# A change to a kernel

A Trainium2 kernel in Tile for eight cores. Each change is traced through the code before it is run; then its result is given, and at the end why.

## The inputs

From the reference program:

~~~python
kernel_name = 'mk_adj_preln_d2_adj_r2_2acc98'
~~~

The reference program's inputs, by name, type and shape, before any split over the cores:

~~~text
x: bfloat16 [32, 256, 128]
adj: bfloat16 [256, 256]
L0_gnn_Wg0: bfloat16 [128, 128]
L0_gnn_bg0: bfloat16 [128]
L0_gnn_Wg1: bfloat16 [128, 128]
L0_gnn_bg1: bfloat16 [128]
L0_gnn_Wih: bfloat16 [4, 512, 128]
L0_gnn_Whh: bfloat16 [4, 512, 128]
L0_gnn_bih: bfloat16 [4, 512]
L0_gnn_bhh: bfloat16 [4, 512]
L1_gnn_Wc: bfloat16 [128, 128]
L1_gnn_bc: bfloat16 [128]
L1_gnn_g1: bfloat16 [128]
L1_gnn_be1: bfloat16 [128]
L1_gnn_Wq: bfloat16 [128, 128]
L1_gnn_Wk: bfloat16 [128, 128]
L1_gnn_Wv: bfloat16 [128, 128]
L1_gnn_Wo: bfloat16 [128, 128]
L1_gnn_bo: bfloat16 [128]
L1_gnn_g2: bfloat16 [128]
L1_gnn_be2: bfloat16 [128]
L1_gnn_W1: bfloat16 [128, 256]
L1_gnn_b1: bfloat16 [256]
L1_gnn_W2: bfloat16 [256, 128]
L1_gnn_b2: bfloat16 [128]
L1_gnn_g3: bfloat16 [128]
L1_gnn_be3: bfloat16 [128]
~~~

## The kernel

This version passes the check below.

~~~python
import concourse.bass as bass
from concourse import mybir
from concourse.masks import make_identity
F32 = mybir.dt.float32
BF = mybir.dt.bfloat16
ACT = mybir.ActivationFunctionType
OP = mybir.AluOpType
AX = mybir.AxisListType
EPS = 1e-5
GATE = [3, 0, 1, 2]
VECS = ["L0_gnn_bg0", "L0_gnn_bg1", "L1_gnn_bc", "L1_gnn_bo", "L1_gnn_b2", "L1_gnn_be2",
        "L1_gnn_g1", "L1_gnn_be1", "L1_gnn_g2", "L1_gnn_g3", "L1_gnn_be3"]
VI = {k.split("_")[-1]: i for i, k in enumerate(VECS)}
NV = len(VECS)
SAFE = 75.0 ** 2 * 32
def input_shard_spec():
    return {"x": (("core_a", "core_b", "hbm"), None, None)}
def kernel(tc, ins, outs):
    nc = tc.nc
    with tc.sbuf_pool(name="const", bufs=1) as cp, \
         tc.sbuf_pool(name="work", bufs=4) as wp, \
         tc.sbuf_pool(name="ls", bufs=8) as lp, \
         tc.psum_pool(name="psB", bufs=8) as pB:
        Kernel(nc, tc, ins, outs[0], cp, wp, lp, pB).run()
def flat(ap):
    n = len(ap.shape)
    if n == 2:
        return ap
    names = "abcd"[: n - 1]
    return ap.rearrange("p " + " ".join(names) + " -> p (" + " ".join(names) + ")")
class Kernel:
    def __init__(self, nc, tc, ins, out, cp, wp, lp, pB):
        self.nc, self.tc, self.ins, self.out = nc, tc, ins, out
        self.cp, self.wp, self.lp, self.pB = cp, wp, lp, pB
        self.W = {}
    def B(self, shape, dt=F32):
        return self.pB.tile(shape, dt, name="psb", tag="psb")
    def ev(self, eng, out, in_, relu=False):
        nc = self.nc
        if eng == "v":
            if relu:
                nc.vector.tensor_scalar(out, in_, 0.0, None, op0=OP.max)
            else:
                nc.vector.tensor_copy(out, in_)
        else:
            return nc.scalar.activation(out, in_, ACT.Relu if relu else ACT.Copy)
    def load(self):
        nc, ins, cp = self.nc, self.ins, self.cp
        self.x = cp.tile([128, 4, 2, 128], BF, name="x")
        xv = ins["x"].rearrange("b (p j) f -> p b j f", j=2)
        self.a2 = cp.tile([128, 2, 256], BF, name="a2")
        self.ident = cp.tile([128, 128], BF, name="ident")
        self.R = cp.tile([128, 128], BF, name="R")
        self.R0 = cp.tile([128, 128], BF, name="R0")
        self.lb = cp.tile([128, 4, 128], BF, name="lb")
        self.rsum = cp.tile([128, 256], BF, name="rsum")
        self.b1row = cp.tile([128, 256], BF, name="b1row")
        self.wih = cp.tile([128, 4, 4, 128], BF, name="wih")
        self.whh = cp.tile([128, 3, 4, 128], BF, name="whh")
        wv = ins["L0_gnn_Wih"].rearrange("w (l q) d -> l w q d", q=4)
        hv = ins["L0_gnn_Whh"].rearrange("w (l q) d -> l w q d", q=4)
        def mat(name, key, eng, shape=(128, 128)):
            t = cp.tile(list(shape), BF, name=name)
            eng.dma_start(out=t[:], in_=ins[key][:, :])
            self.W[name] = t
        def vec(n, eng, R):
            i = VI[n]
            eng.dma_start(out=R[i:i + 1, :], in_=ins[VECS[i]][:].unsqueeze(0))
        nc.sync.dma_start(out=self.x[:, 0], in_=xv[:, 0])
        nc.gpsimd.dma_start(out=self.a2[:], in_=ins["adj"].rearrange("(p j) s -> p j s", j=2))
        nc.scalar.dma_start(out=self.x[:, 1], in_=xv[:, 1])
        nc.sync.dma_start(out=self.x[:, 2:4], in_=xv[:, 2:4])
        make_identity(nc, self.ident[:])
        for t in (self.R0, self.lb, self.rsum, self.R, self.b1row):
            nc.vector.memset(t[:], 0.0)
        mat("wg0", "L0_gnn_Wg0", nc.scalar)
        vec("bg0", nc.gpsimd, self.R0)
        vec("bg1", nc.gpsimd, self.R0)
        mat("wg1", "L0_gnn_Wg1", nc.sync)
        nc.sync.dma_start(out=self.wih[:, 0], in_=wv[:, 0])
        nc.sync.dma_start(out=self.lb[0:4], in_=ins["L0_gnn_bih"].rearrange("w (g u) -> g w u", g=4))
        nc.sync.dma_start(out=self.lb[4:8], in_=ins["L0_gnn_bhh"].rearrange("w (g u) -> g w u", g=4))
        nc.sync.dma_start(out=self.wih[:, 1], in_=wv[:, 1])
        nc.sync.dma_start(out=self.whh[:, 0], in_=hv[:, 1])
        nc.sync.dma_start(out=self.wih[:, 2:4], in_=wv[:, 2:4])
        nc.sync.dma_start(out=self.whh[:, 1:3], in_=hv[:, 2:4])
        for n, k in [("wc", "Wc"), ("wq", "Wq"), ("wk", "Wk"), ("wv", "Wv"), ("wo", "Wo")]:
            mat(n, "L1_gnn_" + k, nc.sync)
        for v in list(VI)[2:]:
            vec(v, nc.sync, self.R)
        mat("w1", "L1_gnn_W1", nc.sync, (128, 256))
        self.w2 = cp.tile([128, 2, 128], BF, name="w2")
        nc.sync.dma_start(out=self.w2[:], in_=ins["L1_gnn_W2"].rearrange("(k p) f -> p k f", p=128))
        self.b1in = cp.tile([1, 256], BF, name="b1in")
        nc.sync.dma_start(out=self.b1in[:], in_=ins["L1_gnn_b1"][:].unsqueeze(0))
        self.mhalf = cp.tile([128, 8], F32, name="mhalf")
        nc.vector.memset(self.mhalf[:], -0.5)
        self.ones = cp.tile([128, 128], BF, name="ones")
        nc.vector.memset(self.ones[:], 1.0)
        self.sel = cp.tile([128, 4], BF, name="sel")
        nc.gpsimd.tensor_tensor(self.sel[:, 1:4], self.ident[:, 0:3], self.ident[:, 4:7], op=OP.add)
        nc.gpsimd.tensor_tensor(self.sel[:, 0:1], self.ident[:, 3:4], self.ident[:, 7:8], op=OP.add)
        self.selb = cp.tile([128, 1], BF, name="selb")
        nc.gpsimd.tensor_tensor(self.selb[:], self.ident[:, VI["b2"]:VI["b2"] + 1],
                                self.ident[:, VI["be2"]:VI["be2"] + 1], op=OP.add)
    def col(self, name):
        i = VI[name]
        return self.ident[:, i:i + 1]
    def bias_rows(self, dst, R, col):
        n = dst.shape[1]
        self.nc.tensor.matmul(dst, col.to_broadcast([128, 128]), R[:].unsqueeze(1).to_broadcast([128, n, 128]),
                              start=True, stop=False)
    def adj(self):
        nc, cp = self.nc, self.cp
        tp = self.B([128, 2, 2, 128], BF)
        for j in range(2):
            for jn in range(2):
                nc.tensor.transpose(tp[:, j, jn, :], self.a2[:, jn, j::2], self.ident[:])
        self.atp = cp.tile([128, 2, 256], BF, name="atp")
        self.atn = cp.tile([128, 2, 256], BF, name="atn")
        nc.scalar.activation(self.atp[:].rearrange("p j (a b) -> p j a b", a=2), tp[:], ACT.Copy)
        for j in range(2):
            nc.scalar.activation(self.atn[:, j].rearrange("p (b a) -> p a b", a=2), tp[:, j], ACT.Copy)
        rs = self.B([1, 256])
        for j in range(2):
            nc.tensor.matmul(rs[:], self.ones[:, 0:1], self.atp[:, j], start=(j == 0), stop=(j == 1))
        nc.scalar.activation(self.rsum[0:1, :], rs[:], ACT.Copy)
    def wtrans(self, src, name, eng):
        nc = self.nc
        ps = self.B([128, 4, 128], BF)
        for q in range(4):
            nc.tensor.transpose(ps[:, q], src[:, q], self.ident[:])
        t = self.cp.tile([128, 4, 128], BF, name=name)
        o = t[:].rearrange("d g (l q) -> d q g l", q=4)
        i = ps[:].rearrange("d q (g l) -> d q g l", g=4)
        self.ev(eng, o, i)
        return t
    def rsqrt(self, var, n):
        nc, wp = self.nc, self.wp
        ve = wp.tile([128, n, 1], F32, name="ve", tag="ve")
        nc.vector.tensor_scalar(ve[:], var, EPS, None, op0=OP.add)
        rstd = wp.tile([128, n, 1], F32, name="rstd", tag="rstd")
        nc.gpsimd.tensor_tensor(rstd[:], ve[:], self.mhalf[:, 0:n].unsqueeze(2), op=OP.pow)
        return rstd
    def stats(self, src, keep=None):
        nc, wp = self.nc, self.wp
        st = wp.tile([128, 2, 6], F32, name="st", tag="st")
        mv = keep if keep is not None else wp.tile([128, 2, 2], F32, name="mv", tag="mv")
        for i in range(2):
            nc.vector.bn_stats(st[:, i], src[:, i])
        for i in range(2):
            nc.vector.bn_aggr(mv[:, i], st[:, i])
        return mv, self.rsqrt(mv[:, :, 1:2], 2)
    def gcn(self, b):
        nc, cp, wp = self.nc, self.cp, self.wp
        mv0 = cp.tile([128, 2, 2], F32, name=f"mv0_{b}")
        mv, rstd = self.stats(self.x[:, b], mv0)
        yield
        xc = cp.tile([128, 2, 128], BF, name=f"xc{b}")
        for i in range(2):
            nc.vector.tensor_scalar(xc[:, i], self.x[:, b, i], mv[:, i, 0:1], None, op0=OP.subtract)
        h0 = wp.tile([128, 2, 128], BF, name="h0", tag="h0")
        nc.vector.scalar_tensor_tensor(h0[:], xc[:], 0.0, rstd[:].to_broadcast([128, 2, 128]), op0=OP.max, op1=OP.mult)
        yield
        G = self.B([128, 256])
        for j in range(2):
            nc.tensor.matmul(G[:], h0[:, j], self.atp[:, j], start=(j == 0), stop=(j == 1))
        gs = wp.tile([128, 256], BF, name="gs", tag="gs")
        self.ev("s", gs[:], G[:])
        yield
        H = self.B([128, 256])
        nc.tensor.matmul(H[:], self.R0[:], self.rsum[:], start=True, stop=False)
        nc.tensor.matmul(H[:], self.W["wg0"][:], gs[:], start=False, stop=True)
        h1 = wp.tile([128, 2, 128], BF, name="h1", tag="h1")
        self.ev("s", flat(h1[:]), H[:], relu=True)
        yield
        U = self.B([128, 2, 128])
        self.bias_rows(U[:], self.R0, self.col("bg1"))
        for j in range(2):
            nc.tensor.matmul(U[:, j], h1[:, j], self.W["wg1"][:], start=False, stop=(j == 1))
        us = wp.tile([128, 2, 128], BF, name="us", tag="us")
        self.ev("v", us[:], U[:])
        yield
        H2 = self.B([128, 256])
        for j in range(2):
            nc.tensor.matmul(H2[:], us[:, j], self.atn[:, j], start=(j == 0), stop=(j == 1))
        hs = cp.tile([128, 256], BF, name=f"hs{b}")
        self.ev("s", hs[:], H2[:], relu=True)
        self.gc[b] = (hs, xc, mv0)
        yield
    def gate_bias(self, dst, p, s0, ns, N):
        self.nc.tensor.matmul(dst, self.lb[:, p - 1], self.sel[:, s0:s0 + ns].unsqueeze(2).to_broadcast([128, ns, N]),
                              start=True, stop=False)
    def lstm_p1(self, hs):
        nc, lp = self.nc, self.lp
        W = self.wihT[0]
        io = self.B([128, 2, 256])
        gg = self.B([128, 1, 256])
        self.gate_bias(gg[:], 1, 3, 1, 256)
        nc.tensor.matmul(gg[:, 0], W[:, GATE[3]], hs[:], start=False, stop=True)
        self.gate_bias(io[:], 1, 0, 2, 256)
        for s in (1, 0):
            nc.tensor.matmul(io[:, s], W[:, GATE[s]], hs[:], start=False, stop=(s == 0))
        tg = lp.tile([128, 256], BF, name="tg1", tag="tg1")
        sg = lp.tile([128, 2, 256], BF, name="sg1", tag="sg1")
        nc.scalar.activation(tg[:], gg[:, 0], ACT.Tanh)
        nc.scalar.activation(sg[:], io[:], ACT.Sigmoid)
        c = lp.tile([128, 256], BF, name="c1", tag="c1")
        nc.vector.tensor_tensor(c[:], sg[:, 1], tg[:], op=OP.mult)
        tcn = lp.tile([128, 256], BF, name="tc1", tag="tc1")
        i = nc.scalar.activation(tcn[:], c[:], ACT.Tanh)
        nc.vector.tensor_tensor(hs[:], sg[:, 0], tcn[:], op=OP.mult)
        return i
    def lstm_step(self, hs, p, k, c, h):
        nc, lp = self.nc, self.lp
        N = 256 // p
        wi, wh = self.wihT[p - 1], self.whhT[p - 2]
        xk = hs[:, k:(N - 1) * p + k + 1:p]
        gt = self.B([128, 4, 128])
        ns = 2 if k == 0 else 3
        slots = [3, 1, 0] if k == 0 else [3, 1, 2, 0]
        NB = 64 if p == 4 else 128
        gt = gt[:, :, 0:NB]
        self.gate_bias(gt, p, 0, 4, NB)
        for s in slots:
            nc.tensor.matmul(gt[:, s, 0:N], wi[:, GATE[s]], xk, start=False, stop=(k == 0 and s == 0))
        if k > 0:
            for s in slots:
                nc.tensor.matmul(gt[:, s, 0:N], wh[:, GATE[s]], h[:], start=False, stop=(s == 0))
        sg = lp.tile([128, 3, N], BF, name="sg", tag=f"sg{p}")
        tg = lp.tile([128, N], BF, name="tg", tag=f"tg{p}")
        nc.scalar.activation(sg[:, 0:ns], gt[:, 0:ns, 0:N], ACT.Sigmoid)
        nc.scalar.activation(tg[:], gt[:, 3, 0:N], ACT.Tanh)
        cn = lp.tile([128, N], BF, name="c", tag=f"c{p}")
        if k == 0:
            nc.vector.tensor_tensor(cn[:], sg[:, 1], tg[:], op=OP.mult)
        else:
            u = lp.tile([128, N], BF, name="u", tag=f"u{p}")
            v = lp.tile([128, N], BF, name="v", tag=f"v{p}")
            nc.vector.tensor_tensor(v[:], sg[:, 2], c[:], op=OP.mult)
            nc.vector.tensor_tensor(u[:], sg[:, 1], tg[:], op=OP.mult)
            nc.vector.tensor_tensor(cn[:], u[:], v[:], op=OP.add)
        tcn = lp.tile([128, N], BF, name="tcn", tag=f"tcn{p}")
        i = nc.scalar.activation(tcn[:], cn[:], ACT.Tanh)
        if k == p - 1:
            nc.vector.tensor_tensor(xk, sg[:, 0], tcn[:], op=OP.mult)
            hn = None
        else:
            hn = lp.tile([128, N], BF, name="h", tag=f"h{p}")
            nc.vector.tensor_tensor(hn[:], sg[:, 0], tcn[:], op=OP.mult)
        return cn, hn, i
    def eig(self):
        nc, cp, wp = self.nc, self.cp, self.wp
        self.i2 = cp.tile([128, 2, 256], BF, name="i2")
        nc.gpsimd.memset(self.i2[:], 0.0)
        for j in range(2):
            nc.gpsimd.tensor_copy(self.i2[:, j, j * 128:(j + 1) * 128], self.ident[:])
        self.mask = cp.tile([128, 2, 256], BF, name="mask")
        nc.vector.tensor_scalar(self.mask[:], self.atp[:], 0.0, -1e9, op0=OP.is_le, op1=OP.mult)
        self.vaug = cp.tile([128, 4, 2, 4, 33], BF, name="vaug")
        nc.gpsimd.memset(self.vaug[:], 1.0)
        onesf = cp.tile([128, 128], F32, name="onesf")
        nc.gpsimd.memset(onesf[:], 1.0)
        a2p = self.a2[:].rearrange("p j (b a) -> p j a b", a=2)
        s2 = cp.tile([128, 2, 2, 128], BF, name="s2")
        for j in range(2):
            nc.gpsimd.tensor_tensor(s2[:, j], self.atp[:, j].rearrange("p (a b) -> p a b", a=2), a2p[:, j], op=OP.add)
        s2f = flat(s2[:])
        junk = wp.tile([128, 512], F32, name="junk", tag="junk")
        yield
        ss = cp.tile([128, 1], F32, name="ss")
        nc.scalar.activation(junk[:], s2f, ACT.Square, accum_out=ss[:])
        fp = self.B([128, 1])
        nc.tensor.matmul(fp[:], onesf[:], ss[:], start=True, stop=True)
        yield
        f2 = cp.tile([128, 1], F32, name="f2")
        nc.vector.tensor_scalar(f2[:], fp[:], 1e-30, None, op0=OP.max)
        rf = cp.tile([128, 1], F32, name="rf")
        nc.gpsimd.tensor_tensor(rf[:], f2[:], self.mhalf[:, 0:1], op=OP.pow)
        i2h = cp.tile([128, 512], BF, name="i2h")
        nc.gpsimd.tensor_scalar(i2h[:], flat(self.i2[:]), 0.5, 0.0, op0=OP.mult, op1=OP.add)
        yield
        Bm = cp.tile([128, 2, 256], BF, name="Bm0")
        nc.vector.scalar_tensor_tensor(flat(Bm[:]), s2f, rf[:], i2h[:], op0=OP.mult, op1=OP.add)
        for it in range(4):
            yield
            ps = self.B([128, 2, 256])
            for jn in range(2):
                for j in range(2):
                    nc.tensor.matmul(ps[:, jn], Bm[:, j, jn * 128:(jn + 1) * 128], Bm[:, j], start=(j == 0), stop=(j == 1))
            Bn = cp.tile([128, 2, 256], BF, name=f"Bm{it + 1}")
            self.ev("s" if it % 2 else "v", Bn[:], ps[:])
            Bm = Bn
        v = self.ones[:, 0:2]
        for it in range(4):
            yield
            ps = self.B([128, 2])
            for jn in range(2):
                for j in range(2):
                    nc.tensor.matmul(ps[:, jn:jn + 1], Bm[:, j, jn * 128:(jn + 1) * 128], v[:, j:j + 1], start=(j == 0), stop=(j == 1))
            vt = cp.tile([128, 2], BF, name=f"vt{it}")
            nc.vector.tensor_copy(vt[:], ps[:])
            v = vt
        yield
        ps = self.B([128, 2])
        for jn in range(2):
            for j in range(2):
                nc.tensor.matmul(ps[:, jn:jn + 1], self.atp[:, j, jn * 128:(jn + 1) * 128], v[:, j:j + 1], start=(j == 0), stop=(j == 1))
        yield
        pr = cp.tile([128, 2, 2], F32, name="pr")
        nc.vector.tensor_tensor(pr[:, 0], ps[:], v[:], op=OP.mult)
        nc.vector.tensor_tensor(pr[:, 1], v[:], v[:], op=OP.mult)
        dp = self.B([128, 2, 2])
        nc.tensor.matmul(flat(dp[:]), onesf[:], flat(pr[:]), start=True, stop=True)
        yield
        nd = cp.tile([128, 2, 1], F32, name="nd")
        nc.vector.tensor_reduce(nd[:], dp[:], axis=AX.X, op=OP.add)
        rd = cp.tile([128, 1], F32, name="rd")
        nc.vector.reciprocal(rd[:], nd[:, 1])
        lam = cp.tile([128, 1], F32, name="lam")
        nc.vector.tensor_tensor(lam[:], nd[:, 0], rd[:], op=OP.mult)
        nc.vector.tensor_scalar(lam[:], lam[:], 1e-8, 0.5, op0=OP.add, op1=OP.mult)
        yield
        sc = cp.tile([128, 1], F32, name="sc")
        nc.vector.reciprocal(sc[:], lam[:])
        self.lt = cp.tile([128, 2, 256], BF, name="lt")
        nc.vector.scalar_tensor_tensor(flat(self.lt[:]), flat(self.atp[:]), sc[:], flat(self.i2[:]),
                                       op0=OP.mult, op1=OP.subtract)
    def center(self, src, name):
        nc, cp = self.nc, self.cp
        m = cp.tile([128, 1], F32, name=name + "m")
        nc.vector.tensor_reduce(m[:], src, axis=AX.X, op=OP.add)
        nc.vector.tensor_scalar(m[:], m[:], 1.0 / 128, None, op0=OP.mult)
        t = cp.tile([128, 128], BF, name=name)
        nc.vector.tensor_scalar(t[:], src, m[:], None, op0=OP.subtract)
        return t
    def l1_consts(self):
        nc, cp = self.nc, self.cp
        ps = self.B([128, 128], BF)
        nc.tensor.transpose(ps[:], self.R[:], self.ident[:])
        self.cols = cp.tile([128, NV], F32, name="cols")
        nc.vector.tensor_copy(self.cols[:], ps[:, 0:NV])
        colb = cp.tile([128, NV], BF, name="colb")
        nc.vector.tensor_copy(colb[:], ps[:, 0:NV])
        yield
        ps = self.B([128, 2, 128])
        for i, n in enumerate(("g3", "be3")):
            nc.tensor.matmul(ps[:, i], self.col(n).to_broadcast([128, 128]), self.R[:], start=True, stop=True)
        self.g3be3 = cp.tile([128, 2, 128], BF, name="g3be3")
        self.ev("s", self.g3be3[:], ps[:])
        yield
        ps = self.B([1, 256])
        nc.tensor.matmul(ps[:], colb[:, VI["be2"]:VI["be2"] + 1], self.W["w1"][:], start=True, stop=True)
        nc.vector.tensor_tensor(self.b1row[0:1, :], ps[:], self.b1in[:], op=OP.add)
        g2c = self.cols[:, VI["g2"]:VI["g2"] + 1]
        self.w1g = cp.tile([128, 256], BF, name="w1g")
        nc.gpsimd.tensor_scalar(self.w1g[:], self.W["w1"][:], g2c, 0.0, op0=OP.mult, op1=OP.add)
        yield
        cm = cp.tile([128, 129], BF, name="cm")
        nc.gpsimd.tensor_scalar(cm[:, 0:128], self.ident[:], 1.0, -1.0 / 128, op0=OP.mult, op1=OP.add)
        nc.gpsimd.memset(cm[:, 128:129], 1.0 / 128)
        self.cm = cm
        self.dg2 = cp.tile([128, 128], BF, name="dg2")
        nc.gpsimd.tensor_scalar(self.dg2[:], cm[:, 0:128], g2c, 0.0, op0=OP.mult, op1=OP.add)
        yield
        self.Rc = self.center(self.R[:], "Rc")
        self.wcc = self.center(self.W["wc"][:], "wcc")
        yield
        self.woc = self.center(self.W["wo"][:], "woc")
        self.w2c = [self.center(self.w2[:, k], f"w2c{k}") for k in range(2)]
        self.hsel = cp.tile([128, 4], F32, name="hself")
        nc.vector.tensor_reduce(self.hsel[:], self.ident[:].rearrange("p (h d) -> p h d", h=4), axis=AX.X, op=OP.add)
        hb = cp.tile([128, 4], BF, name="hsel")
        nc.vector.tensor_copy(hb[:], self.hsel[:])
        self.hsel = hb
    def l1a(self, b):
        hs, xc, mv0 = self.gc[b]
        nc, cp, wp = self.nc, self.cp, self.wp
        hr = self.B([128, 2, 129])
        for j in range(2):
            nc.tensor.matmul(hr[:, j], hs[:, j::2], self.cm[:], start=True, stop=True)
        xr = wp.tile([128, 2, 128], BF, name="xr", tag="xr")
        nc.vector.tensor_tensor(xr[:], xc[:], hr[:, :, 0:128], op=OP.add)
        mt = wp.tile([128, 2, 1], F32, name="mt", tag="mt")
        nc.vector.tensor_tensor(mt[:], mv0[:, :, 0:1], hr[:, :, 128:129], op=OP.add)
        mv, rstd = self.stats(xr)
        yield
        hl = wp.tile([128, 2, 128], BF, name="hl", tag="hl")
        nc.vector.scalar_tensor_tensor(hl[:], xr[:], 0.0, rstd[:].to_broadcast([128, 2, 128]), op0=OP.max, op1=OP.mult)
        yield
        xe = cp.tile([128, 2, 128], BF, name=f"xe{b}")
        for j in range(2):
            nc.gpsimd.tensor_scalar(xe[:, j], xr[:, j], 1.0, mt[:, j], op0=OP.mult, op1=OP.add)
        nc.gpsimd.tensor_tensor(xe[:], xe[:], self.g3be3[:, 1:2].to_broadcast([128, 2, 128]), op=OP.add)
        yield
        X = self.B([128, 2, 128])
        for j in range(2):
            nc.tensor.matmul(flat(X[:]), hl[:, j], self.lt[:, j], start=(j == 0), stop=(j == 1))
        xp = wp.tile([128, 2, 128], BF, name="xp", tag="xp")
        self.ev("s", xp[:], X[:])
        yield
        Hc = self.B([128, 2, 128])
        self.bias_rows(Hc[:], self.Rc, self.col("bc"))
        for j in range(2):
            nc.tensor.matmul(Hc[:, j], xp[:, j], self.wcc[:], start=False, stop=(j == 1))
        mv, rstd = self.stats(Hc)
        yield
        t1 = wp.tile([128, 2, 128], BF, name="t1", tag="t1")
        nc.vector.tensor_tensor(t1[:], Hc[:], rstd[:].to_broadcast([128, 2, 128]), op=OP.mult)
        tph = self.B([128, 2, 128], BF)
        for j in range(2):
            nc.tensor.transpose(tph[:, j], hl[:, j], self.ident[:])
        yield
        tpt = self.B([128, 2, 128], BF)
        for j in range(2):
            nc.tensor.transpose(tpt[:, j], t1[:, j], self.ident[:])
        ra = wp.tile([128, 2, 128], BF, name="ra", tag="ra")
        nc.scalar.activation(ra[:], tpt[:], ACT.Relu, scale=self.cols[:, VI["g1"]:VI["g1"] + 1],
                             bias=self.cols[:, VI["be1"]:VI["be1"] + 1])
        x1T = cp.tile([128, 2, 128], BF, name=f"x1T{b}")
        nc.vector.tensor_tensor(x1T[:], ra[:], tph[:], op=OP.add)
        yield
        qk = self.B([128, 2, 256])
        nc.tensor.matmul(qk[:, 0], self.W["wq"][:], flat(x1T[:]), start=True, stop=True)
        nc.tensor.matmul(qk[:, 1], self.W["wk"][:], flat(x1T[:]), start=True, stop=True)
        qkT = cp.tile([128, 2, 256], BF, name=f"qkT{b}")
        self.ev("s", qkT[:], qk[:])
        yield
        ps = self.B([128, 2, 128])
        for j in range(2):
            nc.tensor.matmul(ps[:, j], x1T[:, j], self.W["wv"][:], start=True, stop=True)
        nc.vector.tensor_copy(self.vaug[:, b, :, :, 0:32], ps[:].rearrange("p j (h d) -> p j h d", h=4))
        yield
        sq = wp.tile([128, 2, 256], BF, name="sq", tag="sq")
        nc.gpsimd.tensor_tensor(sq[:], qkT[:], qkT[:], op=OP.mult)
        yield
        nm = self.B([128, 2, 2, 4])
        for i in range(2):
            for j in range(2):
                nc.tensor.matmul(nm[:, i, j], sq[:, i, j * 128:(j + 1) * 128], self.hsel[:], start=True, stop=True)
        nc.vector.tensor_reduce(self.nrm[:, :, b:b + 1], nm[:].rearrange("p i j h -> p i (j h)"), axis=AX.X, op=OP.max)
        self.la[b] = (x1T, qkT, xe)
        yield
    def scores(self, b, exact=False):
        nc, wp = self.nc, self.wp
        qkT = self.la[b][1]
        P = wp.tile([128, 4, 2, 256], BF, name="P", tag="P")
        if exact:
            nM = wp.tile([128, 2, 4, 1], BF, name="nM", tag="nM")
            mx = wp.tile([128, 2, 4, 1], F32, name="mx", tag="mx")
            mk = wp.tile([128, 2, 256], BF, name="mk", tag="mk")
            nc.vector.tensor_scalar(mk[:], self.a2[:], 0.0, -1e9, op0=OP.is_le, op1=OP.mult)
            for h in range(4):
                sl = slice(32 * h, 32 * h + 32)
                r = self.B([128, 2, 256])
                nc.tensor.matmul(flat(r[:]), self.ident[:], flat(mk[:]), start=True, stop=False)
                kn = qkT[sl, 1].rearrange("d (j p) -> d p j", j=2)
                for jn in range(2):
                    nc.tensor.matmul(r[:, jn].rearrange("n (p j) -> n p j", j=2),
                                     qkT[sl, 0, jn * 128:(jn + 1) * 128], kn, start=False, stop=(jn == 1))
                nc.vector.tensor_reduce(mx[:, :, h], r[:], axis=AX.X, op=OP.max)
            nc.vector.tensor_scalar(nM[:], mx[:], -1.0, None, op0=OP.mult)
        S = []
        for h in range(4):
            s = self.B([128, 2, 256])
            nc.tensor.matmul(flat(s[:]), self.ident[:], flat(self.mask[:]), start=True, stop=False)
            if exact:
                for j in range(2):
                    for jn in range(2):
                        nc.tensor.matmul(s[:, j, jn * 128:(jn + 1) * 128], nM[:, jn, h].to_broadcast([128, 128]),
                                         self.ident[:], start=False, stop=False)
            S.append(s)
        for j in range(2):
            for h in range(4):
                sl = slice(32 * h, 32 * h + 32)
                nc.tensor.matmul(S[h][:, j], qkT[sl, 1, j * 128:(j + 1) * 128], qkT[sl, 0], start=False, stop=(j == 1))
        return P, [nc.scalar.activation(P[:, h], S[h][:], ACT.Exp, scale=32.0 ** -0.5) for h in range(4)]
    def context(self, b, P):
        nc, wp, cp = self.nc, self.wp, self.cp
        po = self.B([128, 2, 4, 33])
        for h in range(4):
            for jn in range(2):
                for j in range(2):
                    nc.tensor.matmul(po[:, jn, h], P[:, h, j, jn * 128:(jn + 1) * 128], self.vaug[:, b, j, h],
                                     start=(j == 0), stop=(j == 1))
        rc = wp.tile([128, 2, 4, 1], F32, name="rc", tag="rc")
        nc.vector.reciprocal(rc[:], po[:, :, :, 32:33])
        o = wp.tile([128, 2, 4, 32], BF, name="o", tag="o")
        nc.vector.tensor_tensor(o[:], po[:, :, :, 0:32], rc[:].to_broadcast([128, 2, 4, 32]), op=OP.mult)
        yield
        tp = self.B([128, 2, 128], BF)
        for j in range(2):
            nc.tensor.transpose(tp[:, j], o[:, j].rearrange("p h d -> p (h d)"), self.ident[:])
        oT = wp.tile([128, 2, 128], BF, name="oT", tag="oT")
        self.ev("s", oT[:], tp[:])
        self.oT[b] = oT
        yield
    def l1b(self, b):
        nc, cp, wp = self.nc, self.cp, self.wp
        x1T, _, xe = self.la[b]
        oT = self.oT[b]
        bc2 = [128, 2, 128]
        y = self.B(bc2)
        self.bias_rows(y[:], self.Rc, self.col("bo"))
        for j in range(2):
            nc.tensor.matmul(y[:, j], x1T[:, j], self.cm[:, 0:128], start=False, stop=False)
        for j in range(2):
            nc.tensor.matmul(y[:, j], oT[:, j], self.woc[:], start=False, stop=(j == 1))
        mv, rstd = self.stats(y)
        xh = wp.tile(bc2, BF, name="xh", tag="xh")
        nc.vector.tensor_tensor(xh[:], y[:], rstd[:].to_broadcast(bc2), op=OP.mult)
        yield
        tp = self.B(bc2, BF)
        for j in range(2):
            nc.tensor.transpose(tp[:, j], xh[:, j], self.ident[:])
        xT = wp.tile(bc2, BF, name="xT", tag="xT")
        self.ev("s", xT[:], tp[:])
        yield
        hp = self.B([128, 2, 256])
        for k in range(2):
            nc.tensor.matmul(hp[:, k], self.b1row[:, k * 128:(k + 1) * 128], self.ident[:, 0:1].to_broadcast([128, 256]),
                             start=True, stop=False)
            nc.tensor.matmul(hp[:, k], self.w1g[:, k * 128:(k + 1) * 128], flat(xT[:]), start=False, stop=True)
        hid = wp.tile([128, 2, 2, 128], BF, name="hid", tag="hid")
        self.gelus.append(nc.scalar.activation(flat(hid[:]), flat(hp[:]), ACT.Gelu))
        yield
        y3 = self.B(bc2)
        self.bias_rows(y3[:], self.Rc, self.selb[:])
        for j in range(2):
            nc.tensor.matmul(y3[:, j], xT[:, j], self.dg2[:], start=False, stop=False)
        for k in range(2):
            for j in range(2):
                nc.tensor.matmul(y3[:, j], hid[:, k, j], self.w2c[k][:], start=False, stop=(k == 1 and j == 1))
        mv, rstd = self.stats(y3)
        t3 = wp.tile(bc2, BF, name="t3", tag="t3")
        nc.vector.tensor_tensor(t3[:], y3[:], rstd[:].to_broadcast(bc2), op=OP.mult)
        yield
        nc.vector.tensor_tensor(t3[:], t3[:], self.g3be3[:, 0:1].to_broadcast(bc2), op=OP.mult)
        nc.vector.tensor_tensor(self.fin[:, b], t3[:], xe[:], op=OP.add)
        yield
    def gather(self, bs):
        nc, tc, cp = self.nc, self.tc, self.cp
        b0, b1 = bs[0], bs[-1] + 1
        ev = self.every[b0]
        with tc.collective(replica_groups=[list(range(8))], shared_outs=[ev[:]], sems=1) as cc:
            (recv,) = cc.sems
            cc.remote_dma_broadcast_einops(ev[:], self.fin[:, b0:b1].rearrange("p b j f -> p (b j f)"),
                                           remote_sem=recv, repeat="R p f -> S p R f")
            cc.wait_inc(recv, 16, acquire=[ev[:]])
        ov = self.out.rearrange("(r b) (p j) f -> b p r j f", r=8, j=2)
        for b in bs:
            n = b1 - b0
            nc.sync.dma_start(out=ov[b], in_=ev[:].rearrange("p r (b j f) -> p r b j f", b=n, j=2)[:, :, b - b0])
    def guard(self):
        nc, tc, cp = self.nc, self.tc, self.cp
        fm = cp.tile([128, 2], F32, name="fm")
        nc.vector.tensor_reduce(fm[:], self.nrm[:], axis=AX.X, op=OP.max)
        every = cp.tile([128, 8, 2], F32, name="everyf")
        with tc.collective(replica_groups=[list(range(8))], shared_outs=[every[:]], sems=1) as cc:
            (recv,) = cc.sems
            cc.remote_dma_broadcast_einops(every[:], fm[:], remote_sem=recv, repeat="R p f -> S p R f")
            cc.wait_inc(recv, 16, acquire=[every[:]])
        yield
        m2 = cp.tile([128, 2], F32, name="m2")
        nc.vector.tensor_reduce(m2[:], every[:].rearrange("p r f -> p f r"), axis=AX.X, op=OP.max)
        e = cp.tile([128, 2], F32, name="e")
        nc.vector.tensor_reduce(e[:], self.a2[:], axis=AX.X, op=OP.max)
        nc.vector.tensor_scalar(e[:], e[:], 0.0, 1e18, op0=OP.is_le, op1=OP.mult)
        nc.vector.tensor_tensor(m2[:], m2[:], e[:], op=OP.add)
        m2a = cp.tile([128, 2], F32, name="m2a")
        nc.vector.tensor_scalar(m2a[:], e[:, 0:1].to_broadcast([128, 2]), e[:, 1:2], None, op0=OP.max)
        nc.vector.tensor_tensor(m2a[:], m2[:], m2a[:], op=OP.add)
        yield
        identf = cp.tile([128, 128], F32, name="identf")
        nc.vector.tensor_copy(identf[:], self.ident[:])
        tp = self.B([1, 2, 128])
        for i in range(2):
            nc.tensor.transpose(tp[:, i], m2a[:, i:i + 1], identf[:])
        m = cp.tile([1, 2], F32, name="mm")
        nc.vector.tensor_reduce(m[:], tp[:], axis=AX.X, op=OP.max)
        ok = cp.tile([1, 1], F32, name="ok")
        nc.vector.tensor_tensor(ok[:], m[:, 0:1], m[:, 1:2], op=OP.mult)
        nc.vector.tensor_scalar(ok[:], ok[:], SAFE, None, op0=OP.is_le)
        self.flag = cp.tile([1, 1], mybir.dt.int32, name="flag")
        nc.vector.tensor_scalar(self.flag[:], ok[:], -1.0, 1.0, op0=OP.mult, op1=OP.add)
        yield
    def order(self, firsts, seconds):
        for s in seconds:
            for f in firsts:
                self.tc.add_manual_dep(s.ins, f.ins.name,
                                       mybir.DependencyInfo(mybir.DependencyClass.NoSync, mybir.DependencyReason.DATA),
                                       reason="activation table order")
    def rr(self, gens):
        gens = list(gens)
        while gens:
            nxt = []
            for g in gens:
                try:
                    next(g)
                    nxt.append(g)
                except StopIteration:
                    pass
            gens = nxt
    def aux(self):
        for p in range(1, 4):
            self.whhT[p - 1] = self.wtrans(self.whh[:, p - 1], f"whhT{p}", "v")
            yield
            if p < 3:
                self.wihT[p + 1] = self.wtrans(self.wih[:, p + 1], f"wihT{p + 1}", "v")
                yield
        yield from self.eig()
        yield from self.l1_consts()
    def run(self):
        nc, cp = self.nc, self.cp
        NB = 4
        self.gc, self.la, self.oT, self.wihT, self.whhT = {}, {}, {}, {}, {}
        self.gelus = []
        self.nrm = cp.tile([128, 2, NB], F32, name="nrm")
        self.fin = cp.tile([128, NB, 2, 128], BF, name="fin")
        self.every = {b: cp.tile([128, 8, 256], BF, name=f"every{b}") for b in range(NB)}
        self.load()
        self.adj()
        def early():
            yield
            yield
            for p in (0, 1):
                self.wihT[p] = self.wtrans(self.wih[:, p], f"wihT{p}", "sv"[p])
                yield
        self.rr([self.gcn(b) for b in range(NB)] + [early()])
        aux = self.aux()
        last = []
        for b in range(NB):
            self.lstm_p1(self.gc[b][0])
        next(aux)
        st = {b: (None, None) for b in range(NB)}
        for p in (2, 3, 4):
            for k in range(p):
                for b in range(NB):
                    if p > 2 or k:
                        next(aux, None)
                    c, h, i = self.lstm_step(self.gc[b][0], p, k, *(st[b] if k else (None, None)))
                    st[b] = (c, h)
                    if p == 4 and k == 3:
                        last.append(i)
        for _ in aux:
            pass
        self.rr([self.l1a(b) for b in range(NB)])
        exps, Ps = [], {}
        guard = self.guard()
        for b in range(NB):
            Ps[b], e = self.scores(b)
            exps += e
            next(guard, None)
            if b:
                self.rr([self.context(b - 1, Ps[b - 1])])
        self.rr([self.context(NB - 1, Ps[NB - 1])])
        for _ in guard:
            pass
        self.order(last, exps)
        def tail(b):
            yield from self.l1b(b)
            self.gather([b])
        self.rr([tail(b) for b in range(NB)])
        self.order(exps, self.gelus)
        rv = nc.values_load(self.flag[:], min_val=0, max_val=1)
        with self.tc.If(rv > 0):
            for b in range(NB):
                P, _ = self.scores(b, exact=True)
                for _ in self.context(b, P):
                    pass
                for _ in self.l1b(b):
                    pass
                self.gather([b])
~~~

## The check

Each version is built for the chip and then run in the instruction-level simulator with its race detector on. The run must end, and the outputs must be finite and agree with the reference within bounds. A version can fail by a data race, a semaphore race, a deadlock, NaN or inf, wrong values, a read of memory that it has not written, or a refusal by the build. The simulator fills memory that was never written with NaN and refuses most reads of bytes that still belong to an earlier tile. Tile gives a tile its slot at its first write; tiles of one tag take their slots in the order in which the code first writes them, while other ready work may be reordered; a deadlock over slots is found when the kernel is built.

## Change 1, to the kernel above

~~~diff
--- before.py
+++ after.py
@@ -12,6 +12,7 @@
         "L1_gnn_g1", "L1_gnn_be1", "L1_gnn_g2", "L1_gnn_g3", "L1_gnn_be3"]
 VI = {k.split("_")[-1]: i for i, k in enumerate(VECS)}
 NV = len(VECS)
+SKEW = [0, 0, 0, 0]
 SAFE = 75.0 ** 2 * 32
 def input_shard_spec():
     return {"x": (("core_a", "core_b", "hbm"), None, None)}
@@ -151,6 +152,18 @@
         for i in range(2):
             nc.vector.bn_aggr(mv[:, i], st[:, i])
         return mv, self.rsqrt(mv[:, :, 1:2], 2)
+    def rstd0(self, src):
+        nc, wp = self.nc, self.wp
+        ss = wp.tile([128, 2, 1], F32, name="ss", tag="ss")
+        junk = wp.tile([128, 2, 128], BF, name="junk", tag="junk")
+        for i in range(2):
+            nc.vector.scalar_tensor_tensor(junk[:, i], src[:, i], 1.0, src[:, i], op0=OP.mult, op1=OP.mult,
+                                           accum_out=ss[:, i])
+        ve = wp.tile([128, 2, 1], F32, name="ve", tag="ve")
+        nc.vector.tensor_scalar(ve[:], ss[:], 1.0 / 128, EPS, op0=OP.mult, op1=OP.add)
+        rstd = wp.tile([128, 2, 1], F32, name="rstd", tag="rstd")
+        nc.gpsimd.tensor_tensor(rstd[:], ve[:], self.mhalf[:, 0:2].unsqueeze(2), op=OP.pow)
+        return rstd
     def gcn(self, b):
         nc, cp, wp = self.nc, self.cp, self.wp
         mv0 = cp.tile([128, 2, 2], F32, name=f"mv0_{b}")
@@ -237,7 +250,7 @@
         else:
             u = lp.tile([128, N], BF, name="u", tag=f"u{p}")
             v = lp.tile([128, N], BF, name="v", tag=f"v{p}")
-            nc.vector.tensor_tensor(v[:], sg[:, 2], c[:], op=OP.mult)
+            nc.gpsimd.tensor_tensor(v[:], sg[:, 2], c[:], op=OP.mult)
             nc.vector.tensor_tensor(u[:], sg[:, 1], tg[:], op=OP.mult)
             nc.vector.tensor_tensor(cn[:], u[:], v[:], op=OP.add)
         tcn = lp.tile([128, N], BF, name="tcn", tag=f"tcn{p}")
@@ -266,7 +279,7 @@
         for j in range(2):
             nc.gpsimd.tensor_tensor(s2[:, j], self.atp[:, j].rearrange("p (a b) -> p a b", a=2), a2p[:, j], op=OP.add)
         s2f = flat(s2[:])
-        junk = wp.tile([128, 512], F32, name="junk", tag="junk")
+        junk = wp.tile([128, 512], BF, name="junke", tag="junke")
         yield
         ss = cp.tile([128, 1], F32, name="ss")
         nc.scalar.activation(junk[:], s2f, ACT.Square, accum_out=ss[:])
@@ -379,19 +392,15 @@
         hr = self.B([128, 2, 129])
         for j in range(2):
             nc.tensor.matmul(hr[:, j], hs[:, j::2], self.cm[:], start=True, stop=True)
-        xr = wp.tile([128, 2, 128], BF, name="xr", tag="xr")
+        xr = cp.tile([128, 2, 128], BF, name=f"xr{b}")
         nc.vector.tensor_tensor(xr[:], xc[:], hr[:, :, 0:128], op=OP.add)
-        mt = wp.tile([128, 2, 1], F32, name="mt", tag="mt")
+        mt = cp.tile([128, 2, 1], F32, name=f"mt{b}")
         nc.vector.tensor_tensor(mt[:], mv0[:, :, 0:1], hr[:, :, 128:129], op=OP.add)
-        mv, rstd = self.stats(xr)
+        rstd = self.rstd0(xr)
         yield
         hl = wp.tile([128, 2, 128], BF, name="hl", tag="hl")
         nc.vector.scalar_tensor_tensor(hl[:], xr[:], 0.0, rstd[:].to_broadcast([128, 2, 128]), op0=OP.max, op1=OP.mult)
         yield
-        xe = cp.tile([128, 2, 128], BF, name=f"xe{b}")
-        for j in range(2):
-            nc.gpsimd.tensor_scalar(xe[:, j], xr[:, j], 1.0, mt[:, j], op0=OP.mult, op1=OP.add)
-        nc.gpsimd.tensor_tensor(xe[:], xe[:], self.g3be3[:, 1:2].to_broadcast([128, 2, 128]), op=OP.add)
         yield
         X = self.B([128, 2, 128])
         for j in range(2):
@@ -403,7 +412,7 @@
         self.bias_rows(Hc[:], self.Rc, self.col("bc"))
         for j in range(2):
             nc.tensor.matmul(Hc[:, j], xp[:, j], self.wcc[:], start=False, stop=(j == 1))
-        mv, rstd = self.stats(Hc)
+        rstd = self.rstd0(Hc)
         yield
         t1 = wp.tile([128, 2, 128], BF, name="t1", tag="t1")
         nc.vector.tensor_tensor(t1[:], Hc[:], rstd[:].to_broadcast([128, 2, 128]), op=OP.mult)
@@ -439,6 +448,10 @@
             for j in range(2):
                 nc.tensor.matmul(nm[:, i, j], sq[:, i, j * 128:(j + 1) * 128], self.hsel[:], start=True, stop=True)
         nc.vector.tensor_reduce(self.nrm[:, :, b:b + 1], nm[:].rearrange("p i j h -> p i (j h)"), axis=AX.X, op=OP.max)
+        xe = cp.tile([128, 2, 128], BF, name=f"xe{b}")
+        for j in range(2):
+            nc.gpsimd.tensor_scalar(xe[:, j], xr[:, j], 1.0, mt[:, j], op0=OP.mult, op1=OP.add)
+        nc.gpsimd.tensor_tensor(xe[:], xe[:], self.g3be3[:, 1:2].to_broadcast([128, 2, 128]), op=OP.add)
         self.la[b] = (x1T, qkT, xe)
         yield
     def scores(self, b, exact=False):
@@ -506,7 +519,7 @@
             nc.tensor.matmul(y[:, j], x1T[:, j], self.cm[:, 0:128], start=False, stop=False)
         for j in range(2):
             nc.tensor.matmul(y[:, j], oT[:, j], self.woc[:], start=False, stop=(j == 1))
-        mv, rstd = self.stats(y)
+        rstd = self.rstd0(y)
         xh = wp.tile(bc2, BF, name="xh", tag="xh")
         nc.vector.tensor_tensor(xh[:], y[:], rstd[:].to_broadcast(bc2), op=OP.mult)
         yield
@@ -531,7 +544,7 @@
         for k in range(2):
             for j in range(2):
                 nc.tensor.matmul(y3[:, j], hid[:, k, j], self.w2c[k][:], start=False, stop=(k == 1 and j == 1))
-        mv, rstd = self.stats(y3)
+        rstd = self.rstd0(y3)
         t3 = wp.tile(bc2, BF, name="t3", tag="t3")
         nc.vector.tensor_tensor(t3[:], y3[:], rstd[:].to_broadcast(bc2), op=OP.mult)
         yield
@@ -628,39 +641,45 @@
                 yield
         self.rr([self.gcn(b) for b in range(NB)] + [early()])
         aux = self.aux()
-        last = []
-        for b in range(NB):
+        last, exps = [], []
+        done = {"lstm": 0, "scores": 0}
+        def lstm(b):
             self.lstm_p1(self.gc[b][0])
-        next(aux)
-        st = {b: (None, None) for b in range(NB)}
-        for p in (2, 3, 4):
-            for k in range(p):
-                for b in range(NB):
-                    if p > 2 or k:
-                        next(aux, None)
-                    c, h, i = self.lstm_step(self.gc[b][0], p, k, *(st[b] if k else (None, None)))
-                    st[b] = (c, h)
-                    if p == 4 and k == 3:
-                        last.append(i)
-        for _ in aux:
-            pass
-        self.rr([self.l1a(b) for b in range(NB)])
-        exps, Ps = [], {}
-        guard = self.guard()
-        for b in range(NB):
-            Ps[b], e = self.scores(b)
-            exps += e
-            next(guard, None)
-            if b:
-                self.rr([self.context(b - 1, Ps[b - 1])])
-        self.rr([self.context(NB - 1, Ps[NB - 1])])
-        for _ in guard:
-            pass
-        self.order(last, exps)
-        def tail(b):
+            yield
+            c = h = None
+            for p in (2, 3, 4):
+                for k in range(p):
+                    c, h, i = self.lstm_step(self.gc[b][0], p, k, c, h)
+                    if h is None:
+                        c = None
+                    yield
+            last.append(i)
+            done["lstm"] += 1
+        def chain(b):
+            for _ in range(SKEW[b]):
+                yield
+            yield from lstm(b)
+            yield from self.l1a(b)
+            while done["lstm"] < NB:
+                yield
+            P, e = self.scores(b)
+            exps.extend(e)
+            done["scores"] += 1
+            yield
+            yield from self.context(b, P)
+            while done["scores"] < NB:
+                yield
             yield from self.l1b(b)
             self.gather([b])
-        self.rr([tail(b) for b in range(NB)])
+        def auxes():
+            for i, _ in enumerate(aux):
+                if i % 3 == 2:
+                    yield
+            while len(self.la) < NB:
+                yield
+            yield from self.guard()
+        self.rr([auxes()] + [chain(b) for b in range(NB)])
+        self.order(last, exps)
         self.order(exps, self.gelus)
         rv = nc.values_load(self.flag[:], min_val=0, max_val=1)
         with self.tc.If(rv > 0):
~~~

### Trace

1. Hunks in order.
- `SKEW = [0, 0, 0, 0]`: a module constant read by `chain`.
- `rstd0(src)`: new. It allocates `wp` tags `ss` [128,2,1] F32 and `junk` [128,2,128] BF, plus the existing tags `ve` and `rstd`. Vector `scalar_tensor_tensor` squares `src` with `accum_out`.
- `lstm_step`: the product into `v` moves from Vector to GpSimd.
- `eig`: the junk tile becomes BF under tag `junke`.
- `l1a`: `xr` and `mt` move to `cp` under per-b names, `stats(xr)` and `stats(Hc)` become `rstd0`, and the `xe` block moves to the last segment.
- `l1b`: `stats(y)` and `stats(y3)` become `rstd0`.
- `run`: phases become four chains plus `auxes()` in one round-robin, with counters `done`.

2. Are the LSTM weights present under their names before use? `auxes` advances `aux` three items per round. Round 1 makes whhT[0], wihT[2], whhT[1]. Round 2 makes wihT[3] and whhT[2], then enters `eig`. Chains run `lstm_p1` in round 1 (wihT[0], from `early`), and p=2 k=0 in round 2 (wihT[1], from `early`). Then p=2 k=1 comes in round 3 (whhT[0]), p=3 in rounds 4 to 6, and p=4 in rounds 7 to 10. Each list entry exists by then, since `auxes()` stands first in the `rr` list.

3. Are `cm`, `lt`, `Rc`, `hsel` and `wcc` ready for `l1a`? `aux` yields 5 times in the transposes, 15 in `eig` and 5 in `l1_consts`: 25 in all, i = 0..24. Rounds 1 to 8 consume 24, and round 9 takes the last and runs the generator out. `lstm` yields 1 + 9 times, so `l1a` begins in round 11. All constants are traced two rounds earlier.

4. State between steps: does k=0 of the next p receive an old `h`? At k = p-1 `hn` is None, so `c = None` follows, and the `k > 0` branches are skipped at k=0. After the last step `i` is the Tanh of p=4, k=3, and `last.append(i)` runs once per chain. The meaning of `last` is kept.

5. Can the PSUM slots (one tag, 8 buffers) close a cycle? Tiles held over a yield are `tph` in `l1a`, and `fp`, `ps` and `dp` in `eig`. `tph0..tph3` occupy 4, then `tpt0` needs a fifth and its readers free both. `eig` is over by round 9, so it does not add to them. In the LSTM rounds each chain's `gt` is read within its segment. In `scores` each chain takes 4: b=0 and b=1 fill all 8, and b=2 needs the slots whose readers are b=0's exps. Those exps wait through `order(last, exps)` only for Tanh instructions traced by round 11. No cycle appears.

6. Do the added order edges point backwards? `while done["lstm"] < NB` and `while done["scores"] < NB` place every exp after every `last`, and every Gelu after all 16 exps. The first `l1b` segment is in round 25 and scores are in round 22. All edges run forward in trace order.

7. SBUF tags of 4: `rstd` is held from `l1a` segment 1 to 2, one for each of four chains, then again from `Hc` to `t1`. `hl` is held from segment 2 to 6, four tiles. `P`, `oT` and `xT` each hold four. Each reaches exactly 4, and the fifth is requested only after readers of the first are traced. `xr` and `mt` are in `cp`, so their late reading by `xe` needs no rotating slot. Space falls: the old `junk` was 4 x 2048 bytes, and the new pair is 4 x 1024 plus 4 x 512.

8. `guard` starts when `len(self.la) == NB`. `la[b]` is set after the `nrm` reduction of the same segment, so the `nrm[:]` read by `fm` has all four columns written. `guard` finishes in round 25 and `self.flag` exists before `values_load`. Its collective is traced before all the `gather` calls, which run in b order.

9. GpSimd product: `sg[:, 2]`, `c` and `v` are all `lp` tiles in SBUF, which GpSimd may touch. The Vector add that reads `v` is a tracked cross-engine dependency.

10. Is sum of squares / 128 the variance? Only for zero mean. `xr` is `xc` (mean subtracted) plus the product with `cm`, whose 128 columns centre it. `Hc` uses `wcc` and `Rc`. `y` uses `Rc`, `cm` and `woc`. `y3` uses `Rc`, `dg2` (rows of `cm` scaled by g2) and `w2c`. Every term has zero row mean up to bf16 rounding. The arithmetic substitution holds.

11. Operands of the new instruction: `nc.vector.scalar_tensor_tensor(junk[:, i], src[:, i], 1.0, src[:, i], op0=OP.mult, op1=OP.mult, accum_out=ss[:, i])`. With `xr` both tensor inputs are SBUF in the same quadrant, which is legal. What of `self.rstd0(Hc)`? `Hc = self.B([128, 2, 128])` is a PSUM tile, and in0 and in1 are both `src[:, i]`, so two tensor inputs lie in PSUM. The same holds for `y` and `y3`. The Trainium skill's PSUM page allows a VectorE instruction at most one tensor input from PSUM; given two, the chip reads the second as zeros without an error. The 1.0 is an immediate and does not count as either input. Nothing copies `Hc` to SBUF first. The removed `bn_stats` took a single input.

12. Consequence: either the operand check refuses the instruction, or the second input reads as zero. In the latter case `ss` = 0, `ve` = EPS, `rstd` is about 316, and `t1` is far too large, giving wrong values. A simulator that ignores the rule would compute the right square. The printed lines do not show which of these applies.

13. Other sides of that instruction: `ss` is F32, so the accumulated output is full precision. `junk` is written and never read. `ve` uses two immediates.

14. Weighing. Scheduling, slots, names and numerics all close. The one violated rule is the pair of PSUM inputs in `rstd0(Hc)`, `rstd0(y)` and `rstd0(y3)`, present on every schedule and met at build time if operands are checked. The forecast is a refusal by the build, with wrong values as second possibility and a pass if the rule is not modelled.

Verdict before the run: the build refuses it (chance of passing: 32 in 100).

### Result

The version was refused by the build.

~~~text
AssertionError: scalar_tensor_tensor: in0 and in1 cannot both be in PSUM; an instruction reads at most one non-scalar input from PSUM (copy one to SBUF first)
~~~

## Trying a fix

Step 11 found it: the message's `in0` and `in1` are both `src[:, i]`, first in PSUM at `rstd0(Hc)`; `y` and `y3` repeat it. The repair must square one PSUM operand; `ACT.Square` with `accum_out`, as in `eig`, does so once inside `rstd0` for every caller.

~~~diff
--- before.py
+++ after.py
@@ -158,6 +158,5 @@
         junk = wp.tile([128, 2, 128], BF, name="junk", tag="junk")
         for i in range(2):
-            nc.vector.scalar_tensor_tensor(junk[:, i], src[:, i], 1.0, src[:, i], op0=OP.mult, op1=OP.mult,
-                                           accum_out=ss[:, i])
+            nc.scalar.activation(junk[:, i], src[:, i], ACT.Square, accum_out=ss[:, i])
         ve = wp.tile([128, 2, 1], F32, name="ve", tag="ve")
         nc.vector.tensor_scalar(ve[:], ss[:], 1.0 / 128, EPS, op0=OP.mult, op1=OP.add)
~~~

Each `ACT.Square` takes one input, which ScalarE may read from PSUM, so all four callers are legal and `ss` keeps its F32 sum. No tile or byte is added. The squares become tracked ScalarE work, ahead of the exps in `l1a` and after them in `l1b`, so no ordering cycle is expected. The remaining risk is a hidden fault of the interleaving over the eight PSUM slots, or the accuracy of variances taken without a mean. Chance of passing: 82 in 100.

The patched version passed the check.

The run confirms that one-input squares pass the check with the new round-robin, `v` on GpSimd and the zero-mean variance; it was not run on a chip. The patch cures the fault for the check. It gives up squaring on VectorE, even for `xr`, which was legal. "must square one PSUM operand" is too strong: a copy of `src` to SBUF inside `rstd0`, which the message suggests, is another place to mend.

## Why change 1 failed

The deciding rule is that a VectorE instruction takes at most one non-scalar input from PSUM. The message states it, and the Trainium skill's PSUM page has the same limit. Before the change these lines were protected by `stats`: `bn_stats(st[:, i], src[:, i])` has one PSUM input, and `bn_aggr` reads the SBUF tile `st`.

On a chip. The build refuses this version, so no program exists and nothing reaches a chip.

The trace in hindsight. The forecast of a refusal was right, and step 11 decided it by following `src` back to a PSUM tile. Step 5 is false in a detail that does not touch the verdict. It lists the PSUM tiles held over a yield and omits `Hc`, which is written in the fifth segment of `l1a` and read by the product into `t1` in the sixth. Four `Hc` and four `tph` tiles make at most 8, and each chain's read of its `Hc` is traced before its `tph`, so no cycle follows. The recount of the numbers agrees: 25 yields in `aux`, `l1a` from round 11, `scores` in round 22, `l1b` from round 25, 4 x 2048 bytes of old junk against 4 x 1024 plus 4 x 512. Step 12 left open whether the operand check refuses or the values go wrong; the result settles that it refuses. The patched version keeps the new round-robin, the GpSimd product and `rstd0` at all four calls, with its squares on ScalarE, so its pass agrees with what steps 2 to 10 conclude.

To carry over. When a Vector instruction takes two non-scalar inputs, one tile named twice included, check for every caller that at most one of them comes from PSUM. A one-input statistic such as `bn_stats` replaced by a square-and-accumulate is one such case.
